# A change to a kernel

A Trainium2 kernel in raw Bass. Each change is traced through the code before it is run; then its result is given, and at the end why.

## The inputs

From the reference program:

~~~python
kernel_name = 'mk_xattn_ffn_d1_seqx_r8_71bc03'
~~~

The reference program's inputs, by name, type and shape:

~~~text
x: float32 [16, 128, 128]
ctx_1024: float32 [16, 128, 128]
L0_xattn_Wq: float32 [8, 64]
L0_xattn_bq: float32 [64]
L0_xattn_Wk: float32 [8, 64]
L0_xattn_bk: float32 [64]
L0_xattn_Wv: float32 [8, 64]
L0_xattn_bv: float32 [64]
L0_xattn_Wo: float32 [1024, 128]
L0_xattn_bo: float32 [128]
L0_ffn_router_w: float32 [128, 8]
L0_ffn_wv: float32 [8, 128, 512]
L0_ffn_sv: float32 [8, 1, 512]
L0_ffn_w: float32 [8, 128, 512]
L0_ffn_s: float32 [8, 1, 512]
L0_ffn_w1: float32 [8, 512, 128]
L0_ffn_s1: float32 [8, 1, 128]
~~~

## The kernel

This version passes the check below. Parts that the changes do not touch are left out, as marked.

~~~python
import math
from contextlib import ExitStack
import concourse.bass as bass
from concourse import mybir
ALU = mybir.AluOpType
ACT = mybir.ActivationFunctionType
AX_X = mybir.AxisListType.X
F32 = mybir.dt.float32
I32 = mybir.dt.int32
U32 = mybir.dt.uint32
P = 128
NT = 16
G = 4
NG = NT // G
H = 16
HD = 8
# ... lines 17 to 29 left out
MID_G = NG - 1
MID = -(-(TOP * TOKENS * MID_G // NG - E * (P - 1)) // P)
# ... lines 32 to 47 left out
def xattn_moe_kernel(nc, x, ctx, Wq, bq, Wk, bk, Wv, bv, Wo, bo, router_w, wv, sv, w, s, w1, s1, out):
    stack = ExitStack()
    with stack:
        def sb(name, shape, dt=F32):
            return stack.enter_context(nc.sbuf_tensor(name, shape, dt))
        def sem(name):
            return stack.enter_context(nc.semaphore(name))
        bank = [stack.enter_context(nc.psum_tensor(f"bank{i}", [P, 512], F32)) for i in range(8)]
# ... lines 56 to 70 left out
        ident = sb("ident", [P, P])
        ones = sb("ones", [P, P])
        before = sb("before", [P, P])
        head_mask = sb("head_mask", [P, H])
# ... lines 75 to 88 left out
        qT_rep = sb("qT_rep", [DK, H, HD])
# ... lines 90 to 96 left out
        q_proj = sb("q_proj", [P, HD + 1, H])
# ... lines 98 to 102 left out
        ctx_ig = sb("ctx_ig", [P, NT, HD, H])
# ... lines 104 to 109 left out
        xnT = sb("xnT", [P, G, P])
        qk = sb("qk", [P, 2, HD, H * H])
        neg_max = sb("neg_max", [P, 2, H])
        scoresT = sb("scoresT", [P, 2, P])
# ... lines 114 to 120 stand in the diff
        mv2 = sb("mv2", [P, NT, 2])
        vtmp2 = sb("vtmp2", [P, G])
        centre2 = sb("centre2", [P, G])
        root_p = sb("root_p", [P, G])
# ... lines 125 to 197 left out
        ld_small, ld_wo, ld_bo, ld_router, ld_sv = (sem(n) for n in (
            "ld_small", "ld_wo", "ld_bo", "ld_router", "ld_sv"))
        ld_x = [sem(f"ld_x{g}") for g in range(NG)]
        ld_ctx = [sem(f"ld_ctx{g}") for g in range(NG)]
        ld_wv, ld_wg, ld_gs, ld_w1, ld_s1 = (sem(n) for n in ("ld_wv", "ld_wg", "ld_gs", "ld_w1", "ld_s1"))
        pool_set = sem("pool_set")
        setup_pe, setup_dve, setup_step = sem("setup_pe"), sem("setup_dve"), sem("setup_step")
        ln1_mv, ln1_rstd, ln1_shift = sem("ln1_mv"), sem("ln1_rstd"), sem("ln1_shift")
        ln1_eps, ln1_centre = sem("ln1_eps"), sem("ln1_centre")
        ln1_stats = sem("ln1_stats")
        ctx_turned = sem("ctx_turned")
        xn_ready, xnT_psum, xnT_ready = sem("xn_ready"), sem("xnT_psum"), sem("xnT_ready")
        q_psum, qk_ready = sem("q_psum"), sem("qk_ready")
        sT_psum, sT_ready = sem("sT_psum"), sem("sT_ready")
        s_psum, max_ready, s_shifted = sem("s_psum"), sem("max_ready"), sem("s_shifted")
        p_ready, sum_ready, inv_ready = (sem(n) for n in ("p_ready", "sum_ready", "inv_ready"))
# ... lines 214 to 220 stand in the diff
            sem(n) for n in ("mv2_ready", "eps2_ready", "rstd2_ready", "centre2_ready", "shift2_ready"))
        xn2_ready, carry_ready, meta_ready = sem("xn2_ready"), sem("carry_ready"), sem("meta_ready")
        rows_ready, xn2T_psum, xn2T_ready, logits_psum = (
            sem(n) for n in ("rows_ready", "xn2T_psum", "xn2T_ready", "logits_psum"))
        logits_shifted, logits_exp, picked_ready, gates_ready, rank_psum, pos_ready = (
            sem(n) for n in ("logits_shifted", "logits_exp", "picked_ready", "gates_ready", "rank_psum", "pos_ready"))
        route_step = sem("route_step")
        scattered = [[sem(f"scattered{g}_{b}") for b in range(2)] for g in range(NG)]
        counts_psum, counts_read, table_step, early_ready, mid_ready, table_ready, spared = (
            sem(n) for n in ("counts_psum", "counts_read", "table_step", "early_ready", "mid_ready", "table_ready", "spared"))
        pool_table, left_ready = sem("pool_table"), sem("left_ready")
        prefilled = [sem(f"prefilled{g}") for g in range(NG)]
        xs_loaded = [sem(f"xs_loaded{b}") for b in range(XB)]
        y_sent = [sem(f"y_sent{b}") for b in range(XB)]
        xsT_psum, xsT_ready, gate_psum, val_psum = (
            sem(n) for n in ("xsT_psum", "xsT_ready", "gate_psum", "val_psum"))
        g_tile_ready, v_tile_ready = sem("g_tile_ready"), sem("v_tile_ready")
        act_ready, hid_ready, y_psum, yo_ready = (sem(n) for n in ("act_ready", "hid_ready", "y_psum", "yo_ready"))
# ... lines 239 to 241 left out
        got_rows = [sem(f"got_rows{n}") for n in range(len(CHUNKS))]
        pair_sum, fin_ready, stored = sem("pair_sum"), sem("fin_ready"), sem("stored")
        cleared, tokens_set, token_step, whose_ready, kept_psum = (
            sem(n) for n in ("cleared", "tokens_set", "token_step", "whose_ready", "kept_psum"))
        POOL_SET, EPS_SET = 17, 8
        SHARES = {3: 4, 4: 4, 6: 6, 7: 4, 8: 4, 10: 6, 11: 4}
        assert sum(SHARES.values()) == E * FC
        AHEAD = 2
        POOL_KEYS = 11
        NORM, LOGITS, PLACES = 6, 7, 8
# ... lines 252 to 258 stand in the diff
            t = g * G + (AHEAD + j - lag)
            if isinstance(t, int) and not 0 <= t < NT:
                return None
            return t, (AHEAD + j - lag) % 2
        def quarter_of(j, lag):
            return (AHEAD + j - lag) % G
        def q_bank(b):
            return bank[1 + 4 * b]
        def group_at(g, j, lag):
            if (AHEAD + j - lag) % G:
                return None
            n = g + (AHEAD + j - lag) // G
            return None if isinstance(n, int) and not 0 <= n < NG else (n,)
# ... lines 272 to 277 left out
        def second_on(t):
            return not isinstance(t, int) or t >= 2
        def first_on(t):
            return not isinstance(t, int) or t >= 1
# ... lines 282 to 284 left out
        def values(eng, t, b, g0, g1):
            many = g1 - g0
            keys = ctx_sb[:, t, :].rearrange("p (g i) -> p g i", g=H)
            return eng.tensor_tensor(pv[:, b, g0:g1, :, :],
                                     probs[:, b, :, g0:g1].rearrange("p h g -> p g h").unsqueeze(3).to_broadcast([P, many, H, HD]),
                                     keys[:, g0:g1, :].unsqueeze(2).to_broadcast([P, many, H, HD]), ALU.mult)
# ... lines 291 to 319 left out
        def experts_of(eng, table, at, many):
            table(eng.tensor_tensor_scan(tile_end[:, :], ones[:, 0:E], n_tiles[:, :], 0.0, ALU.mult, ALU.add))
            table(eng.tensor_tensor(passed[:, 0:many, :], tile_no[:, 0:many, :],
                                    tile_end[:, :].unsqueeze(1).to_broadcast([P, many, E]), ALU.is_ge))
# ... lines 324 to 326 left out
        def jumps_of(eng, table, at, many):
            table(eng.tensor_tensor(jumps[:, 0:many, :], passed[:, 0:many, :],
                                    jump[:, :].unsqueeze(1).to_broadcast([P, many, E]), ALU.mult))
# ... lines 330 to 335 left out
        twice = lambda w: w.unsqueeze(1).to_broadcast([w.shape[0], 2, DK])
        SMALL = ((q9[0:HD, :], Wq), (k9[0:HD, :], Wk), (q9[HD:HD + 1, :], bq.unsqueeze(0)),
                 (v9[0:HD, :].rearrange("p (a v) -> p a v", a=2), twice(Wv)), (k9[HD:HD + 1, :], bk.unsqueeze(0)),
                 (v9[HD:HD + 1, :].rearrange("p (a v) -> p a v", a=2), twice(bv.unsqueeze(0))))
        out_rows = out.rearrange("t p d -> p t d")
        with nc.Block() as block:
            @block.sync
            def _(sp):
# ... lines 344 to 368 left out
                for n in range(NG):
                    rows = blocks[:, n * G * P:(n + 1) * G * P, :].rearrange("e (p r) w -> p e (r w)", p=P)
                    sp.dma_start(rows, pad_rows[:, :, :].rearrange("p r w -> p (r w)").unsqueeze(1).to_broadcast([P, E, G * ROWW])).then_inc(
# ... lines 372 to 380 left out
                for g in range(EARLY_G, MID_G):
# ... lines 382 to 388 left out
                for g in range(MID_G, NG):
# ... lines 390 to 411 left out
            def _(pool):
# ... lines 413 to 418 left out
                built(pool.memset(ident[:, :], 0.0))
                built(pool.affine_select(out=ident[:, :], in_=ident[:, :], compare_op=ALU.not_equal, fill=1.0,
                                         base=0, pattern=[[-1, P]], channel_multiplier=1))
                built(pool.memset(head_mask[:, :], SCALE))
                built(pool.affine_select(out=head_mask[:, :], in_=head_mask[:, :], compare_op=ALU.is_ge, fill=0.0,
                                         base=0, pattern=[[-HD, H]], channel_multiplier=1))
                built(pool.affine_select(out=head_mask[:, :], in_=head_mask[:, :], compare_op=ALU.is_ge, fill=0.0,
                                         base=HD - 1, pattern=[[HD, H]], channel_multiplier=-1))
# ... lines 427 to 463 left out
                def second_rstd(n, first=0, end=G, done=None):
                    done = n + 1 if done is None else done
                    at, of = slice(n * G + first, n * G + end), slice(first, end)
                    pool.wait_ge(mean2_ready, n * G + end)
                    pool.tensor_tensor(centre2[:, of], mv2[:, at, 0], root_p[:, of], ALU.mult).then_inc(centre2_ready, 1)
                    pool.wait_ge(mv2_ready, n * G + end)
                    pool.tensor_tensor(vtmp2[:, of], mv2[:, at, 1], eps[:, of], ALU.add).then_inc(eps2_ready, 1)
                    pool.wait_ge(eps2_ready, done)
                    pool.tensor_tensor(rstd2[:, of], vtmp2[:, of], minus_half[:, of], ALU.pow).then_inc(rstd2_ready, 1)
                    pool.wait_ge(rstd2_ready, done)
                    pool.wait_ge(centre2_ready, done)
                    pool.tensor_tensor(shift2[:, of], centre2[:, of], rstd2[:, of], ALU.mult).then_inc(shift2_ready, 1)
                def step(g, j):
                    a = tile_at(g, j, 1)
                    if a and a[0] < POOL_TILES:
                        t, b = a
                        if t % G == 0:
                            pool.wait_ge(ld_ctx[t // G], 16)
                        pool.wait_ge(p_ready, t + 1)
# ... lines 483 to 489 stand in the diff
                        if a := group_at(g, j, lag):
                            to_send = sends(a[0])
                            if lag in to_send:
                                scatters(a[0], max([0] + [to_send[m] for m in to_send if m < lag]), to_send[lag])
                def scatters(n, first, end):
                    if first == 0:
                        pool.wait_ge(prefilled[n], 16)
                        pool.wait_ge(rows_ready, (n + 2) * TOP)
                        pool.wait_ge(meta_ready, (n + 1) * 2)
                        pool.wait_ge(pos_ready, n + 2)
                    rows, pos = rows_of[set_of(n)], pos_of[set_of(n)]
                    for m in range(first, end):
                        if n == EARLY_G and m and m % 2 == 0:
                            for half in scattered[n]:
                                pool.wait_ge(half, 16 * (m // 2))
                        if n >= MID_G and m >= 2:
                            pool.wait_ge(scattered[n][m % 2], 16 * (m // 2))
                        pool.indirect_dma_start(
                            out=routed[:, :],
                            out_offset=bass.IndirectOffsetOnAxis(ap=pos[:, m % TOP, m // TOP:m // TOP + 1], axis=0),
                            in_=rows[:, m // TOP, m % TOP, :], in_offset=None,
                            bounds_check=last_row).then_inc(scattered[n][m % 2], 16)
# ... lines 512 to 523 left out
                    else:
                        table(pool.tensor_tensor(early[:, 0:E], early_end[:, 1:], early_end[:, 0:E], ALU.subtract))
                        table(pool.tensor_scalar(jump_left[:, :], early[:, 1:E + 1], float(P), float(REGION), ALU.mult, ALU.add))
                    pool.tensor_scalar(left_no[:, :], tile_no[:, 0:LEFT, 0], early[:, 0:1], None,
                                       ALU.add).then_inc(left_ready, 1)
# ... lines 529 to 539 stand in the diff
                def owners(n):
                    c = (SENT + n) % XB
                    pool.wait_ge(xs_loaded[c], 16 * ((SENT + n) // XB + 1))
                    pool.tensor_copy(kept_dest[:, n:n + 1], xs_i[:, c, P:P + 1]).then_inc(token_step, 1)
                    pool.wait_ge(token_step, 2 * n + 1)
# ... lines 545 to 565 left out
            def _(act):
# ... lines 567 to 573 left out
                act.dma_start(out_bias[HD:HD + 1, :], bo.unsqueeze(0)).then_inc(ld_bo, 16)
                act.dma_start(sv_rows[:, :], sv.rearrange("e a (c p) -> (e a c) p", p=P)).then_inc(ld_sv, 16)
                act.dma_start(router[:, :], router_w).then_inc(ld_router, 16)
                def turn(g):
                    at = slice(g * G, g * G + G)
                    act.wait_ge(ld_ctx[g], 16)
                    nc.scalar.copy(ctx_ig[:, at, :, :],
                                   ctx_sb[:, at, :].rearrange("p t (h i) -> p t i h", h=H)).then_inc(ctx_turned, 1)
# ... lines 582 to 589 stand in the diff
                        t, b = a
                        act.wait_ge(sT_psum, t + 1)
                        if first_on(t):
                            act.wait_ge(s_psum, t)
                        nc.scalar.copy(scoresT[:, :, :].rearrange("p c t -> p (c t)"),
                                       bank[2][:, 0:2 * P]).then_inc(sT_ready, 1)
# ... lines 596 to 624 stand in the diff
                    if now == min(SHARES):
                        act.wait_ge(ld_w1, 16)
                        act.wait_ge(sv_ready, 1)
                    first = sum(SHARES[n] for n in SHARES if n < now)
# ... lines 629 to 631 left out
                def first_normed(t):
                    if t % G == 0:
                        act.wait_ge(ln1_shift, t // G + 1)
                    if second_on(t):
# ... lines 636 to 641 stand in the diff
                        act.wait_ge(zT_ready, t - 1)
                    nc.scalar.copy(invT[:, t % 2, :], bank[0][:, P:2 * P]).then_inc(invT_ready, 1)
                def residual(t):
                    act.wait_ge(o_psum, t + 1)
                    nc.scalar.activation(x_sb[:, t, :], bank[4][:, P:2 * P], ACT.Copy,
                                         accum_out=sum2[:, t:t + 1]).then_inc(x2_ready, 1)
# ... lines 648 to 655 left out
                def gates_in(n):
                    rows, gates = rows_of[set_of(n)], gates_of[set_of(n)]
                    act.wait_ge(gates_ready, n + 1)
                    nc.scalar.copy(rows[:, :, :, P + 1], gates[:, :, :]).then_inc(meta_ready, 1)
                def exponentials(t):
                    act.wait_ge(s_shifted, t + 1)
                    if second_on(t):
                        act.wait_ge(pv_pool, t - 1)
# ... lines 664 to 673 left out
                def turned(n):
                    act.wait_ge(xn2T_psum, n + 2)
                    act.wait_ge(logits_psum, n + 1)
                    nc.scalar.copy(xn2T[:, :, :].rearrange("p t n -> p (t n)"), bank[6][:, :]).then_inc(xn2T_ready, 1)
                def rows_but_gates(n):
# ... lines 679 to 683 left out
                    for k in range(TOP):
                        nc.scalar.copy(rows[:, :, k, 0:P], xn2[:, :, :]).then_inc(rows_ready, 1)
                    nc.scalar.copy(rows_i[:, :, :, P], dest[:, bass.ds(n * G, G), :]).then_inc(meta_ready, 1)
                def logits_exponentials(n):
                    act.wait_ge(logits_shifted, n + 1)
                    nc.scalar.activation(r3[:, :, :], r2[:, :, :], ACT.Exp).then_inc(logits_exp, 1)
                def value_weights(t, c):
# ... lines 691 to 698 left out
                    if second_on(t):
                        act.wait_ge(val_psum, t - 1)
                    nc.scalar.copy(v_tile[:, c % 2, :], v_sb[:, bass.ds(at, F)]).then_inc(v_tile_ready, 1)
                def rows_turned(t, c):
                    act.wait_ge(xsT_psum, t + 1)
                    nc.scalar.copy(xsT[:, c % 2, :], bank[0][:, 0:P]).then_inc(xsT_ready, 1)
                def gelu(t, c):
                    act.wait_ge(gate_psum, t + 1)
                    if second_on(t):
# ... lines 708 to 712 left out
                        value_weights(*a[:2])
                        rows_turned(*a[:2])
                    if a := ffn_tile(i, k, 1, (1,)):
                        gelu(*a[:2])
# ... lines 717 to 744 stand in the diff
                normed(NG - 1, 0, G - 1, NG)
                rows_turned(3, 3)
                value_weights(3, 3)
                gelu(2, 2)
# ... lines 749 to 753 left out
                logits_exponentials(NG - 1)
                load_gelu()
# ... lines 756 to 762 left out
                gates_in(NG - 1)
# ... lines 764 to 768 left out
            def _(pe):
                pe.sem_inc(logits_psum, 1)
                pe.sem_inc(xn2T_psum, 1)
                def keep_warm(many, at=bank[7]):
                    for _ in range(many):
                        nc.tensor.matmul(at[:, 0:P], ident[:, :], ident[:, :], start=True, stop=True)
                pe.wait_ge(pool_set, 2)
                keep_warm(9)
                pe.wait_ge(ld_small, 16 * len(SMALL))
                nc.tensor.transpose(bank[0][0:DK, 0:HD + 1], q9[:, :], ident[0:HD + 1, 0:HD + 1])
                nc.tensor.transpose(bank[0][0:DK, 16:17 + HD], k9[:, :], ident[0:HD + 1, 0:HD + 1])
                nc.tensor.transpose(bank[0][:, 32:33 + HD], v9[:, :], ident[0:HD + 1, 0:HD + 1]).then_inc(setup_pe, 1)
                keep_warm(6)
# ... lines 782 to 785 left out
                keep_warm(4)
                pe.wait_ge(setup_dve, 2)
                def value_product():
                    pe.wait_ge(ld_sv, 16)
                    nc.tensor.transpose(bank[6][:, 0:E * FC], sv_rows[:, :], ident[0:E * FC, 0:E * FC])
# ... lines 791 to 796 left out
                def value_turned():
                    pe.wait_ge(setup_dve, 4)
                    nc.tensor.transpose(bank[7][:, 0:P], o_projT[:, :], ident[:, :])
                    nc.tensor.transpose(bank[7][0:HD, P:2 * P], out_biasT[:, :], ident[:, :]).then_inc(setup_pe, 1)
                def step(g, j):
                    t_now = g * G + j
                    if a := tile_at(g, j, -1):
                        t, b = a
                        pe.wait_ge(xnT_ready, t + 1)
                        if second_on(t):
                            pe.wait_ge(qk_ready, t - 1)
                        elif t == 0:
                            pe.wait_ge(setup_dve, 3)
                        nc.tensor.matmul(q_bank(b)[:, 0:P], xnT[:, quarter_of(j, -1), :],
                                         q_proj[:, 0:HD, :].rearrange("p i h -> p (i h)"),
# ... lines 812 to 825 stand in the diff
                            pe.wait_ge(sT_ready, t)
                        pe.wait_ge(qk_ready, t + 1)
                        for c in range(2):
                            part = bank[2][:, c * P:(c + 1) * P]
                            for i in range(HD):
# ... lines 831 to 842 stand in the diff
                            pe.wait_ge(s_shifted, t)
                        nc.tensor.matmul(bank[3][:, 0:H * H], xnT[:, quarter_of(j, 0), :],
                                         q_proj[:, HD, :].unsqueeze(2).to_broadcast([P, H, H]), start=True, stop=False)
                    if a := tile_at(g, j, 0):
                        t, b = a
                        pe.wait_ge(sT_ready, t + 1)
                        for c in range(2):
                            mm = nc.tensor.matmul(bank[3][:, c * P:(c + 1) * P], scoresT[:, c, :], ident[:, :],
                                                  start=False, stop=(c == 1), is_transpose=True)
                        mm.then_inc(s_psum, 1)
                    if a := tile_at(g, j, 2):
                        value_sum(a[0])
                    if a := group_at(g, j, LOGITS):
                        second_turn(a[0])
                    if t_now == EARLY_TABLE:
                        counts(EARLY_G)
                    if isinstance(g, int) and (g, j) == (-1, 3):
# ... lines 860 to 876 stand in the diff
                    if first_on(t):
                        pe.wait_ge(x2_ready, t)
                    for key in range(H):
                        if t == NT - 1 and key == H // 2:
                            pe.wait_ge(pv_dve, NT + 1)
                        mm = nc.tensor.matmul(bank[4][:, 0:P], pv[:, t % 2, key, :, :].rearrange("p h i -> p (h i)"), ident[:, :],
                                              start=(key == 0), stop=(key == H - 1), is_transpose=True)
                    mm.then_inc(zT_psum, 1)
                def output_sum(t):
                    pe.wait_ge(zT_ready, t + 1)
                    o = bank[4][:, P:2 * P]
                    nc.tensor.matmul(o, zT[:, t % 2, :], o_proj[:, :], start=True, stop=False)
                    nc.tensor.matmul(o, bias_col[:, :].to_broadcast([P, P]), ident[:, :], start=False, stop=False,
                                     is_transpose=True)
                    nc.tensor.matmul(o, ident[:, :], x_sb[:, t, :], start=False, stop=True).then_inc(o_psum, 1)
                def second_turn(n):
                    pe.wait_ge(xn2T_ready, n + 1)
                    for m in range(G):
                        pe.wait_ge(xn2_ready, n * G + (m + 1))
                        mm = nc.tensor.transpose(bank[6][:, m * P:m * P + P], xn2[:, m, :], ident[:, :])
                    mm.then_inc(xn2T_psum, 1)
                def router_product(n):
                    pe.wait_ge(xn2T_ready, n + 2)
                    pe.wait_ge(pos_ready, n + 1)
                    if n >= EARLY_G:
                        pe.wait_ge(counts_read, n - EARLY_G + 1)
                    for m in range(G):
                        mm = nc.tensor.matmul(bank[7][:, m * E:m * E + E], xn2T[:, m, :], router[:, :],
                                              start=True, stop=True)
                    mm.then_inc(logits_psum, 1)
                def places(n):
                    pe.wait_ge(picked_ready, n + 1)
                    rank = bank[7][:, 64:64 + G * E]
                    nc.tensor.matmul(rank, before[:, :], picked_at(n), start=True, stop=False)
                    nc.tensor.matmul(rank, ones[:, :], runs[:, :, 0:G].rearrange("p e t -> p t e"),
                                     start=False, stop=True).then_inc(rank_psum, 1)
                def counts(groups):
                    pe.wait_ge(carry_ready, groups)
                    pe.wait_ge(pos_ready, groups + 1)
                    if groups == NG:
                        nc.tensor.matmul(bank[7][:, 128:128 + LEVELS * E], ones[:, :],
                                         runs[:, :, 0:G + 1:G // (LEVELS - 1)].rearrange("p e t -> p t e"),
                                         start=True, stop=True).then_inc(counts_psum, 1)
                    else:
                        nc.tensor.matmul(bank[7][:, 128:128 + E], ones[:, :], carry_at(groups), start=True, stop=True).then_inc(counts_psum, 1)
# ... lines 922 to 926 left out
                def turn_rows(t, c, r):
                    pe.wait_ge(xs_loaded[c % XB], uses(r, c) * 16)
                    if first_on(t):
                        pe.wait_ge(xsT_ready, t)
                    else:
                        pe.wait_ge(invT_ready, NT)
                    nc.tensor.transpose(bank[0][:, 0:P], xs[:, c % XB, 0:P], ident[:, :]).then_inc(xsT_psum, 1)
                def products(t, c, ahead=True, halves=(0, 1)):
# ... lines 935 to 937 left out
                    if second_on(t):
# ... lines 939 to 951 left out
                def down(t, c):
# ... lines 953 to 958 left out
                    elif second_on(t):
# ... lines 960 to 966 left out
                def ffn(i, k):
                    if a := ffn_tile(i, k, 2, (2,)):
                        turn_rows(*a)
                    if a := ffn_tile(i, k, 1, (1,)):
                        products(*a[:2], ahead=k + 1 < XB)
                    if a := ffn_tile(i, k, 0, (0,)):
# ... lines 973 to 992 stand in the diff
                down(1, 1)
                turn_rows(4, 4, 0)
                second_turn(NG - 1)
                products(3, 3)
                router_product(NG - 1)
                down(2, 2)
                turn_rows(5, 5, 0)
                products(4, 4)
                down(3, 3)
                turn_rows(6, 6, 0)
                products(5, 5)
                places(NG - 1)
                down(4, 4)
                ffn_steps(pe, ffn, 4, {5: lambda: counts(NG)})
                nc.tensor.matmul(bank[7][:, 0:LAST * P], ident[:, :], x_sb[:, DONE[-2]:, :].rearrange("p t d -> p (t d)"),
# ... lines 1008 to 1016 left out
            def _(dve):
# ... lines 1018 to 1040 left out
                small(v.tensor_copy(qT_rep[:, :, :], bank[0][0:DK, 0:HD].unsqueeze(1).to_broadcast([DK, H, HD])))
                small(v.tensor_reduce(wq_sum[:, :], bank[0][0:DK, 0:HD], AX_X, ALU.add))
                small(v.tensor_scalar(bq_rep[:, :], bank[0][0:DK, HD:HD + 1].to_broadcast([DK, P]), wq_sum[:, 0:1], None,
# ... lines 1044 to 1054 left out
                small(v.tensor_tensor(q_proj[:, :, :], bank[1][:, 0:HD + 1].unsqueeze(2).to_broadcast([P, HD + 1, H]),
                                      head_mask[:, :].unsqueeze(1).to_broadcast([P, HD + 1, H]), ALU.mult))
                v.scalar_tensor_tensor(q_proj[:, :, :], bank[1][:, 16:17 + HD].unsqueeze(2).to_broadcast([P, HD + 1, H]),
# ... lines 1058 to 1072 left out
                def step(g, j):
                    if a := tile_at(g, j, 0):
                        t, b = a
                        if isinstance(t, int) and t in (0, G):
                            dve.wait_ge(ctx_turned, 1 if t == 0 else NG)
                        dve.wait_ge(q_psum, t + 1)
                        if second_on(t):
                            dve.wait_ge(sT_psum, t - 1)
                        v.tensor_tensor(qk[:, b, :, :].rearrange("p i (h g) -> p i h g", h=H),
# ... lines 1082 to 1089 stand in the diff
                            for n in range(2, NG):
                                statistics(n)
# ... lines 1092 to 1097 stand in the diff
                        sums(a[0])
                    if a := tile_at(g, j, 1):
                        value_share(a[0], first_key(a[0]))
                    if a := group_at(g, j, PLACES):
                        choices(a[0])
                    if g * G + j == EARLY_TABLE + 1:
                        early_counts()
                def maximum(t):
                    b = t % 2
                    dve.wait_ge(s_psum, t + 1)
                    scores = bank[3][:, 0:H * H].rearrange("p (h g) -> p h g", h=H)
                    v.tensor_reduce(neg_max[:, b, :], scores, AX_X, ALU.max, negate=True).then_inc(max_ready, 1)
                    dve.wait_ge(max_ready, t + 1)
                    if second_on(t):
                        dve.wait_ge(p_ready, t - 1)
                    v.tensor_tensor(shifted[:, b, :, :], scores,
                                    neg_max[:, b, :].unsqueeze(2).to_broadcast([P, H, H]), ALU.add).then_inc(s_shifted, 1)
                def value_share(t, first, end=H):
                    dve.wait_ge(p_ready, t + 1)
                    if second_on(t):
                        dve.wait_ge(zT_psum, t - 1)
                    values(v, t, t % 2, first, end).then_inc(pv_dve, 1)
                def sums(t):
                    b = t % 2
                    dve.wait_ge(p_ready, t + 1)
# ... lines 1123 to 1130 stand in the diff
                        v.tensor_copy(bias_col[:, :], bank[6][:, 64:65])
                    dve.wait_ge(zT_psum, t + 1)
                    dve.wait_ge(invT_ready, t + 1)
                    if second_on(t):
                        dve.wait_ge(o_psum, t - 1)
                    v.tensor_tensor(zT[:, t % 2, :], bank[4][:, 0:P], invT[:, t % 2, :], ALU.mult).then_inc(zT_ready, 1)
                def wide(x):
                    return x.unsqueeze(2).to_broadcast
                def choices(n):
                    maxima(n)
                    ranked(n)
                def maxima(n):
                    logits = bank[7][:, 0:G * E].rearrange("p (t e) -> p t e", t=G)
                    dve.wait_ge(logits_psum, n + 2)
                    v.memset(pause_dve[:, 1:2], 0.0)
                    for m in range(G):
                        v.max(top8[:, m, :], logits[:, m, :]).then_inc(route_step, 1)
                    dve.wait_ge(route_step, n * CHAIN + 4)
                    v.tensor_copy(best, top8[:, :, 0]).then_inc(route_step, 1)
                    v.tensor_tensor(r2[:, :, 0:E], logits, wide(top8[:, :, 0])([P, G, E]), ALU.subtract)
                    dve.wait_ge(route_step, n * CHAIN + 5)
                    v.tensor_tensor(r2[:, :, E:], top8[:, :, 0:TOP], wide(best)([P, G, TOP]),
                                    ALU.subtract).then_inc(logits_shifted, 1)
                def ranked(n):
                    logits = bank[7][:, 0:G * E].rearrange("p (t e) -> p t e", t=G)
                    for m in range(G):
                        v.max_index(order[:, m, :], top8[:, m, :], logits[:, m, :]).then_inc(route_step, 1)
                    dve.wait_ge(route_step, n * CHAIN + 9)
                    v.tensor_tensor(pick[:, :, :, :], expert_col.unsqueeze(1).to_broadcast([P, TOP, G, E]),
                                    order[:, :, 0:TOP].rearrange("p t k -> p k t").unsqueeze(3).to_broadcast([P, TOP, G, E]),
                                    ALU.is_equal).then_inc(route_step, 1)
                    dve.wait_ge(route_step, n * CHAIN + 10)
                    v.tensor_reduce(picked_at(n), pick[:, :, :, :].rearrange("p k t e -> p t e k"),
                                    AX_X, ALU.add).then_inc(route_step, 1)
                    dve.wait_ge(route_step, n * CHAIN + 11)
                    v.tensor_tensor_scan(runs[:, :, :].rearrange("p e t -> p (e t)"),
                                         keep[:, :, :].rearrange("p e t -> p (e t)"),
                                         picked_of[n % 2][:, :, :].rearrange("p e t -> p (e t)"),
                                         0.0, ALU.mult, ALU.add).then_inc(picked_ready, 1)
                    v.tensor_reduce(carry_at(n + 1), picked_of[n % 2][:, :, :], AX_X, ALU.add).then_inc(carry_ready, 1)
                def positions(n):
# ... lines 1172 to 1178 left out
                    v.tensor_tensor(slot_of[:, :, :, :], pick[:, :, :, :],
                                    rank.unsqueeze(1).to_broadcast([P, TOP, G, E]), ALU.mult).then_inc(route_step, 1)
                    dve.wait_ge(route_step, n * CHAIN + 12)
                    v.reciprocal(r_inv, r_sum).then_inc(route_step, 1)
# ... lines 1183 to 1195 left out
                def early_counts():
                    dve.wait_ge(counts_psum, 1)
                    v.tensor_tensor(over[:, :, 0:most], in_bank.unsqueeze(2).to_broadcast([P, E, most]),
# ... lines 1199 to 1209 left out
                def mid_table():
                    dve.wait_ge(counts_psum, 2)
                    dve.wait_ge(left_ready, 1)
                    v.tensor_tensor(over[:, :, 0:MID_G * G], in_bank.unsqueeze(2).to_broadcast([P, E, MID_G * G]),
                                    tile_edges[:, :, 1:MID_G * G + 1], ALU.is_ge).then_inc(counts_read, 1)
                    dve.wait_ge(counts_read, 2)
                    table(v.tensor_reduce(n_tiles[:, :], over[:, :, 0:MID_G * G], AX_X, ALU.add))
# ... lines 1217 to 1225 left out
                def late_ends():
                    dve.wait_ge(counts_psum, 3)
                    dve.wait_ge(left_ready, 2)
                    table(v.tensor_tensor(over2[:, :, :, :].rearrange("p a e t -> p (a e) t"),
                                          bank[7][:, 128:128 + LEVELS * E].unsqueeze(2).to_broadcast([P, LEVELS * E, NT]),
                                          tile_edges[:, :, :].unsqueeze(1).to_broadcast([P, LEVELS, E, NT]), ALU.is_gt))
# ... lines 1232 to 1238 left out
                def late_passed():
                    table(v.tensor_tensor(passed2[:, :, :], tile_no[:, 0:LEFT, 0].unsqueeze(2).to_broadcast([P, LEFT, LEVELS * E]),
                                          tile_end2[:, :].unsqueeze(1).to_broadcast([P, LEFT, LEVELS * E]), ALU.is_ge))
# ... lines 1242 to 1246 left out
                def late_offsets():
                    table(v.tensor_tensor(jumps2[:, :, :], passed2[:, :, :],
                                          flat(jump2[:, :, :]).unsqueeze(1).to_broadcast([P, LEFT, LEVELS * E]), ALU.mult))
# ... lines 1250 to 1255 left out
                def gate_weights(t, c):
# ... lines 1257 to 1261 left out
                    if second_on(t):
# ... lines 1263 to 1265 left out
                def hidden(t, c):
                    dve.wait_ge(val_psum, t + 1)
                    dve.wait_ge(act_ready, t + 1)
                    if second_on(t):
                        dve.wait_ge(y_psum, t - 1)
                    v.tensor_tensor(hid[:, c % 2, :], bank[3 + c % 2][:, :], act_sb[:, c % 2, :],
                                    ALU.mult).then_inc(hid_ready, 1)
# ... lines 1273 to 1279 left out
                def ffn(i, k):
                    if a := ffn_tile(i, k, 2, (2,)):
                        gate_weights(*a[:2])
                    if a := ffn_tile(i, k, 1, (1,)):
                        hidden(*a[:2])
                    if a := ffn_tile(i, k, 0, (0,)):
                        gated(*a[:2])
                for t in STEADY:
                    step(t // G, t % G)
# ... lines 1289 to 1306 stand in the diff
                gate_weights(3, 3)
                hidden(2, 2)
                gated(1, 1)
                gate_weights(4, 4)
                hidden(3, 3)
                maxima(NG - 1)
                gated(2, 2)
                gate_weights(5, 5)
                ranked(NG - 1)
                gate_weights(6, 6)
                hidden(4, 4)
                gated(3, 3)
                positions(NG - 1)
                hidden(5, 5)
# ... lines 1321 to 1361 left out
~~~

## The check

Each version is built for the chip and then run in the instruction-level simulator with its race detector on. The run must end, and the outputs must be finite and agree with the reference within bounds. A version can fail by a data race, a semaphore race, a deadlock, NaN or inf, wrong values, a read of memory that it has not written, or a refusal by the build. The simulator fills memory that was never written with NaN and refuses most reads of bytes that still belong to an earlier tile.

## Change 1, to the kernel above

~~~diff
--- before.py
+++ after.py
@@ -114,7 +114,8 @@
         shifted = sb("shifted", [P, 2, H, H])
         probs = sb("probs", [P, 2, H, H])
         rowsum = sb("rowsum", [P, 2, H])
-        rowinv = sb("rowinv", [P, 2, H, HD])
+        rowinv = sb("rowinv", [P, 2, H])
+        inv_wide = sb("inv_wide", [P, 2, P])
         pv = sb("pv", [P, 2, H, H, HD])
         zT = sb("zT", [P, 2, P])
         invT = sb("invT", [P, 2, P])
@@ -214,7 +215,7 @@
         pv_pool, pv_dve = sem("pv_pool"), sem("pv_dve")
         zT_psum, zT_ready, o_psum, x2_ready = (sem(n) for n in ("zT_psum", "zT_ready", "o_psum", "x2_ready"))
         sv_ready, bias_psum = sem("sv_ready"), sem("bias_psum")
-        inv_psum, invT_ready = sem("inv_psum"), sem("invT_ready")
+        wide_ready, inv_psum, invT_ready = sem("wide_ready"), sem("inv_psum"), sem("invT_ready")
         w1_scaled = sem("w1_scaled")
         mean2_ready = sem("mean2_ready")
         mv2_ready, eps2_ready, rstd2_ready, centre2_ready, shift2_ready = (
@@ -252,7 +253,9 @@
         EARLY_TABLE = EARLY_G * G + 3
         POOL_TILES = NT - 1
         def first_key(t):
-            return POOL_KEYS if t < POOL_TILES else 0
+            if t >= POOL_TILES:
+                return 0
+            return POOL_KEYS if t < PLACES - 1 else POOL_KEYS - 2
         def sends(n):
             return {9: 2, 10: 3, 11: 5, 12: G * TOP} if n < EARLY_G - 1 else {9: 2, 11: G * TOP}
         def tile_at(g, j, lag):
@@ -483,7 +486,7 @@
                         pool.wait_ge(pv_dve, t + 1)
                         if second_on(t):
                             pool.wait_ge(zT_psum, t - 1)
-                        values(pool, t, b, 0, POOL_KEYS).then_inc(pv_pool, 1)
+                        values(pool, t, b, 0, first_key(t)).then_inc(pv_pool, 1)
                     if a := group_at(g, j, NORM):
                         second_rstd(a[0])
                     for lag in range(PLACES + 1, PLACES + 1 + G):
@@ -529,11 +532,10 @@
                 for t in STEADY:
                     step(t // G, t % G)
                 left_table(False)
+                second_rstd(NG - 1, 0, G - 1, NG)
                 scatters(NG - 2, 0, 2)
-                second_rstd(NG - 1, 0, G - 1, NG)
-                scatters(NG - 2, 2, 4)
                 second_rstd(NG - 1, G - 1, G, NG + 1)
-                scatters(NG - 2, 4, 6)
+                scatters(NG - 2, 2, 6)
                 left_table(True)
                 scatters(NG - 2, 6, G * TOP)
                 scatters(NG - 1, 0, G * TOP)
@@ -582,8 +584,18 @@
                 def load_gelu():
                     nc.scalar.activation(pause_act[:, :], eps[:, 0:1], ACT.Gelu_apprx_tanh)
                 def step(g, j):
+                    if a := tile_at(g, j, -2):
+                        t, b = a
+                        act.wait_ge(xnT_psum, t + 1)
+                        if t >= G:
+                            act.wait_ge(s_psum, t - (G - 1))
+                        nc.scalar.copy(xnT[:, quarter_of(j, -2), :], bank[0][:, 0:P]).then_inc(xnT_ready, 1)
+                    if a := tile_at(g, j, 3):
+                        inverse_turned(a[0])
                     if a := tile_at(g, j, 1):
                         exponentials(a[0])
+                    if a := tile_at(g, j, 2):
+                        inverse_wide(a[0])
                     if a := group_at(g, j, PLACES):
                         turned(a[0])
                     if a := tile_at(g, j, 0):
@@ -596,29 +608,22 @@
                     for n, turns in enumerate(((-1, 0), (-1, 3), (0, 0), (0, 1))):
                         if (g, j) == turns:
                             turn(n)
+                    if a := tile_at(g, j, 3):
+                        residual(a[0])
                     if a := group_at(g, j, LOGITS):
                         normed(a[0], 0, G // 2)
                     if a := tile_at(g, j, 3):
-                        residual(a[0])
                         second_mean(a[0])
                         second_squares(a[0])
                     if a := group_at(g, j, LOGITS):
                         normed(a[0], G // 2)
-                    if a := tile_at(g, j, 2):
-                        inverse_turned(a[0])
+                    if a := tile_at(g, j, -3):
+                        first_normed(a[0])
                     if a := group_at(g, j, PLACES):
                         logits_exponentials(a[0])
                         rows_but_gates(a[0])
-                    if a := tile_at(g, j, -2):
-                        t, b = a
-                        act.wait_ge(xnT_psum, t + 1)
-                        if t >= G:
-                            act.wait_ge(s_psum, t - (G - 1))
-                        nc.scalar.copy(xnT[:, quarter_of(j, -2), :], bank[0][:, 0:P]).then_inc(xnT_ready, 1)
                     if g * G + j in SHARES:
                         value_scales(g * G + j)
-                    if a := tile_at(g, j, -3):
-                        first_normed(a[0])
                     if a := group_at(g, j, PLACES + 1):
                         gates_in(a[0])
                 def value_scales(now):
@@ -636,6 +641,12 @@
                         act.wait_ge(xnT_psum, t - 1)
                     nc.scalar.activation(xn[:, t % 2, :], x_sb[:, t, :], ACT.Identity, scale=rstd[:, t:t + 1],
                                          bias=shift[:, t:t + 1]).then_inc(xn_ready, 1)
+                def inverse_wide(t):
+                    act.wait_ge(inv_ready, t + 1)
+                    if second_on(t):
+                        act.wait_ge(inv_psum, t - 1)
+                    nc.scalar.copy(inv_wide[:, t % 2, :].rearrange("p (h i) -> p h i", h=H),
+                                   rowinv[:, t % 2, :].unsqueeze(2).to_broadcast([P, H, HD])).then_inc(wide_ready, 1)
                 def inverse_turned(t):
                     act.wait_ge(inv_psum, t + 1)
                     if second_on(t):
@@ -717,28 +728,31 @@
                 first_normed(0)
                 for t in STEADY:
                     step(t // G, t % G)
+                inverse_turned(NT - 3)
                 exponentials(NT - 1)
+                inverse_wide(NT - 2)
                 turned(NG - 2)
                 residual(NT - 3)
+                inverse_wide(NT - 1)
+                inverse_turned(NT - 2)
                 second_mean(NT - 3)
                 second_squares(NT - 3)
-                inverse_turned(NT - 2)
+                logits_exponentials(NG - 2)
+                inverse_turned(NT - 1)
                 rows_but_gates(NG - 2)
-                logits_exponentials(NG - 2)
                 residual(NT - 2)
                 second_mean(NT - 2)
                 second_squares(NT - 2)
-                inverse_turned(NT - 1)
+                load_gelu()
                 value_weights(0, 0)
-                load_gelu()
-                gates_in(NG - 2)
                 rows_turned(0, 0)
-                residual(NT - 1)
                 rows_turned(1, 1)
                 value_weights(1, 1)
+                residual(NT - 1)
                 gelu(0, 0)
                 second_mean(NT - 1)
                 second_squares(NT - 1)
+                gates_in(NG - 2)
                 rows_turned(2, 2)
                 value_weights(2, 2)
                 gelu(1, 1)
@@ -812,14 +826,20 @@
                                          start=True, stop=True).then_inc(q_psum, 1)
                     if isinstance(g, int) and (g, j) == (-1, AHEAD):
                         value_product()
+                    if a := group_at(g, j, PLACES + 1):
+                        places(a[0])
                     if a := tile_at(g, j, -2):
                         t, b = a
+                        if t >= 6:
+                            pe.wait_ge(invT_ready, t - 5)
                         pe.wait_ge(xn_ready, t + 1)
                         if first_on(t):
                             pe.wait_ge(xnT_ready, t)
                         nc.tensor.transpose(bank[0][:, 0:P], xn[:, b, :], ident[:, :]).then_inc(xnT_psum, 1)
                         if isinstance(t, int) and t < 2:
                             keep_warm(2)
+                    if a := tile_at(g, j, 3):
+                        turn_inverse(a[0])
                     if a := tile_at(g, j, 0):
                         t, b = a
                         if first_on(t):
@@ -831,12 +851,10 @@
                                 mm = nc.tensor.matmul(part, qk[:, b, i, c * P:(c + 1) * P], ident[:, :],
                                                       start=(i == 0), stop=(i == HD - 1), is_transpose=True)
                         mm.then_inc(sT_psum, 1)
-                    if a := group_at(g, j, PLACES + 1):
-                        places(a[0])
+                    if a := group_at(g, j, PLACES):
+                        router_product(a[0])
                     if a := tile_at(g, j, 3):
                         output_sum(a[0])
-                    if a := group_at(g, j, PLACES):
-                        router_product(a[0])
                     if a := tile_at(g, j, 0):
                         t, b = a
                         if first_on(t):
@@ -860,17 +878,17 @@
                         value_turned()
                     if isinstance(g, int) and (g, j) == (0, G - 1):
                         pe.wait_ge(ld_router, 16)
+                def turn_inverse(t):
+                    pe.wait_ge(wide_ready, t + 1)
+                    if first_on(t):
+                        pe.wait_ge(invT_ready, t)
+                    nc.tensor.transpose(bank[0][:, P:2 * P], inv_wide[:, t % 2, :], ident[:, :]).then_inc(inv_psum, 1)
                 def value_sum(t):
                     if not first_on(t):
                         pe.wait_ge(sv_ready, 1)
                         pe.wait_ge(ld_bo, 16)
                         nc.tensor.matmul(bank[6][:, 64:65], out_bias[:, :], ones[0:HD + 1, 0:1],
                                          start=True, stop=True).then_inc(bias_psum, 1)
-                    pe.wait_ge(inv_ready, t + 1)
-                    if first_on(t):
-                        pe.wait_ge(invT_ready, t)
-                    nc.tensor.transpose(bank[0][:, P:2 * P], rowinv[:, t % 2, :, :].rearrange("p h i -> p (h i)"),
-                                        ident[:, :]).then_inc(inv_psum, 1)
                     pe.wait_ge(pv_dve, t + 1)
                     if t < POOL_TILES:
                         pe.wait_ge(pv_pool, t + 1)
@@ -973,20 +991,23 @@
                         down(*a[:2])
                 for t in STEADY:
                     step(t // G, t % G)
+                turn_inverse(NT - 3)
                 output_sum(NT - 3)
                 router_product(NG - 2)
+                turn_inverse(NT - 2)
                 value_sum(NT - 2)
-                places(NG - 2)
+                turn_inverse(NT - 1)
                 output_sum(NT - 2)
-                keep_warm(9, bank[5])
+                keep_warm(12, bank[5])
+                turn_rows(0, 0, 0)
                 value_sum(NT - 1)
-                counts(MID_G)
-                turn_rows(0, 0, 0)
-                output_sum(NT - 1)
                 turn_rows(1, 1, 0)
                 products(0, 0)
+                output_sum(NT - 1)
+                places(NG - 2)
                 turn_rows(2, 2, 0)
                 products(1, 1)
+                counts(MID_G)
                 down(0, 0)
                 turn_rows(3, 3, 0)
                 products(2, 2)
@@ -1082,8 +1103,6 @@
                                         q_bank(b)[:, 0:P].rearrange("p (i h) -> p i h", i=HD).unsqueeze(3).to_broadcast([P, HD, H, H]),
                                         ctx_ig[:, t, :, :].unsqueeze(2).to_broadcast([P, HD, H, H]),
                                         ALU.mult).then_inc(qk_ready, 1)
-                    if a := tile_at(g, j, 3):
-                        z_scaled(a[0])
                     if a := tile_at(g, j, 1):
                         if a[0] == 0:
                             projection_parts()
@@ -1092,6 +1111,8 @@
                         maximum(a[0])
                         if a[0] == 1:
                             output_projection()
+                    if a := tile_at(g, j, 3):
+                        z_scaled(a[0])
                     if a := group_at(g, j, PLACES + 1):
                         positions(a[0])
                     if a := tile_at(g, j, 2):
@@ -1123,8 +1144,8 @@
                     v.tensor_reduce(rowsum[:, b, :], probs[:, b, :, :], AX_X, ALU.add).then_inc(sum_ready, 1)
                     dve.wait_ge(sum_ready, t + 1)
                     if second_on(t):
-                        dve.wait_ge(zT_psum, t - 1)
-                    v.reciprocal(rowinv[:, b, :, :], rowsum[:, b, :].unsqueeze(2).to_broadcast([P, H, HD])).then_inc(inv_ready, 1)
+                        dve.wait_ge(wide_ready, t - 1)
+                    v.reciprocal(rowinv[:, b, :], rowsum[:, b, :]).then_inc(inv_ready, 1)
                 def z_scaled(t):
                     if t == 0:
                         dve.wait_ge(bias_psum, 1)
@@ -1289,18 +1310,19 @@
                 maximum(NT - 1)
                 z_scaled(NT - 3)
                 sums(NT - 2)
+                sums(NT - 1)
+                maxima(NG - 2)
                 early_table()
-                choices(NG - 2)
-                sums(NT - 1)
                 z_scaled(NT - 2)
                 value_share(NT - 1, 0, H // 2)
                 value_share(NT - 1, H // 2)
-                positions(NG - 2)
                 gate_weights(0, 0)
+                ranked(NG - 2)
                 z_scaled(NT - 1)
                 gate_weights(1, 1)
+                positions(NG - 2)
+                hidden(0, 0)
                 mid_table()
-                hidden(0, 0)
                 gate_weights(2, 2)
                 hidden(1, 1)
                 gated(0, 0)
~~~

### Trace

1. Hunks in diff order.
- `rowinv` shrinks to [P,2,H]; `inv_wide` [P,2,P] is new.
- Semaphore `wide_ready` is new.
- `first_key` gives 11, then 9 from tile 7, and 0 for the last tile; the pool uses `first_key(t)`.
- Pool tail: `second_rstd` and `scatters` are reordered.
- ACT step: the `xnT` copy (bank 0, columns 0:P) moves to the front; `inverse_turned` (bank 0, P:2P) moves to lag 3; `inverse_wide` is added at lag 2; `residual` and `first_normed` move.
- `inverse_wide` is defined. The ACT tail is reordered.
- PE step: `places` moves up; an `invT_ready` wait is added before the xn transpose; `turn_inverse` at lag 3 follows it; `router_product` precedes `output_sum`.
- `turn_inverse` is split out of `value_sum`. The PE tail is reordered.
- DVE: `z_scaled` comes after `maximum`; `sums` writes a narrow reciprocal; the tail is reordered.

2. Storage and shapes. `rowinv` goes from 1024 to 128 bytes a partition and `inv_wide` adds 1024, so growth is 128 bytes. The copy's output [P,16,8] and its broadcast input [P,16,8] agree, in SBUF, on ScalarE. `sums` writes `rowinv[:, b, :]` before `.then_inc(inv_ready, 1)`, and `inverse_wide` waits `inv_ready, t + 1`. Nothing is read unwritten.

3. Slot reuse. `sums(t)` overwrites `rowinv[b]`, last read by `inverse_wide(t-2)`; `dve.wait_ge(wide_ready, t - 1)` needs exactly that copy. `inverse_wide(t)` overwrites `inv_wide[t%2]`, last read by transpose t-2; `act.wait_ge(inv_psum, t - 1)` covers it. For t=2 both values are 1. These close.

4. Key shares. For t=6 the pool writes keys 0..10 and DVE 11..15; for t=7 the pool writes 0..8 and DVE 9..15. `value_share(a[0], first_key(a[0]))` uses the same function, so no key is missed or doubled. Tile 15 belongs wholly to DVE.

5. Tile numbers per step. With now = g*G+j: lag -2 is now+4, lag -1 now+3, lag 0 now+2, lag 1 now+1, lag 2 now, lag 3 now-1. At now=6 ACT copies xnT(10), runs `inverse_turned(5)`, `exponentials(7)`, then `inverse_wide(6)`. PE transposes xn(10) and then calls `turn_inverse(5)`.

6. Does a cycle arise in the steady loop? PE's xn(10) needs `xn_ready` 11, from `first_normed(10)` in ACT step 5, and `invT_ready` 5, from `inverse_turned(4)` in ACT step 5. `turn_inverse(5)` needs `wide_ready` 6, from ACT step 5. DVE `z_scaled(5)` needs `invT_ready` 6 from early ACT step 6, and `sums(6)` then feeds `inverse_wide(6)`. `exponentials(7)` needs `maximum(7)`, which now precedes `z_scaled`. Every dependency points backwards. `router_product` waits on `turned`, behind `inverse_wide`; the DVE work that feeds it needs no later PE instruction. No cycle.

7. Bank 0, first direction: can PE write xn(10) into columns 0:P while ACT still reads inverse 4 from P:2P? The new `pe.wait_ge(invT_ready, t - 5)` asks for 5, which is inverse 4 read. At t=6, now=2, it asks for 1, inverse 0. Closed. For t=4 and 5 no inverse has been transposed yet.

8. Bank 0, second direction: can PE write inverse 5 into P:2P while ACT reads xn(10) from 0:P? ACT's read begins after `act.wait_ge(xnT_psum, t + 1)`, value 11, incremented by the xn(10) transpose. The next PE writer of bank 0 is `nc.tensor.transpose(bank[0][:, P:2 * P], inv_wide[:, t % 2, :], ...)`, whose waits are `wide_ready, t + 1` = 6 and `invT_ready, t` = 5. Value 6 comes from `inverse_wide(5)` in ACT step 5; value 5 from `inverse_turned(4)` in ACT step 5. Both precede ACT step 6's xnT(10) copy. No wait demands `xnT_ready` 11 in between. Since both can already hold, PE may run the second transpose right behind the first, just as xn(10)'s completion releases ACT's read.

9. Was it ordered before? The old ACT order was `inverse_turned(now)` and then the xnT copy, while PE issued xn(now+4) and later the inverse transpose of now. The wait on `inv_psum` in `inverse_turned` held both ACT reads until both PE writes had completed, and the next xn transpose waited for `xnT_ready`. Moving the copy to the front of ACT's step removed that protection.

10. Do disjoint columns excuse it? The Trainium skill's PSUM page says that a TensorE write and a ScalarE read of one bank and quadrant collide at any address in that bank, and that the hardware does not stall. Both accesses cover all 128 partitions of bank 0. Elsewhere the code orders by bank: `value_sum` waits `x2_ready, t` before writing bank 4 columns 0:P, though `residual` reads P:2P. First trip of the new overlap: now=1, xn(5) against `turn_inverse(0)`; it recurs up to now=11, xn(15) against inverse 10.

11. PE tail. `turn_inverse(13)`, `(14)`, `(15)` each wait for the previous `invT_ready`, and `turn_rows(0,0,0)` waits `invT_ready, NT`, so bank 0 is ordered there. `output_sum(15)` now follows `products(0, 0)`; the waits inside `products` are left out, so whether one of them needs `residual(15)` cannot be settled here.

12. Other tails. `places(2)` precedes `counts(3)`, whose `pos_ready` 4 comes from `positions(2)`, placed in DVE before `mid_table`. `maxima(2)` and `ranked(2)` keep their `route_step` totals: 4, then 5, then 9. ACT's `gates_in(2)` follows `residual(15)`, and PE issues `output_sum(15)` before `places(2)`. The pool needs tiles 12 to 14 of `mean2_ready` before `scatters(2,0,2)`, and ACT produces these before `gates_in`. No cycle in the printed lines.

13. Weighing. Slot reuse, shapes and printed waits hold. The bank 0 overlap of step 8 has no ordering on any schedule, is first met in the first steady steps, and is close in time because the two PE transposes are adjacent. The unseen `products` waits are only a possibility and come later. The forecast is a PSUM bank conflict between PE's `turn_inverse` write and ACT's `xnT` copy.

Verdict before the run: it fails with a data race (chance of passing: 14 in 100).

### Result

The version failed with a data race.

~~~text
PsumBankConflict: PSUM bank conflict (core 0): Activation READ(bank0) and the earlier PE WRITE(bank0) both use PSUM bank 0, partitions 0-31, and nothing orders them: the earlier instruction is PE instruction #125 and engine Activation is only synchronized with PE instructions through #124.
Prior Instruction I-2596 :  PE Matmult wait:S[wide_ready]>=1 out=[dt.float32@bank0_set+128:[[512, 128], [1, 128]]] in=[dt.float32@ident_set:[[128, 128], [1, 128]], dt.float32@inv_wide_set:[[256, 128], [1, 128]]] start_tensor_calc=True stop_tensor_calc=True is_transpose=True tile_size=(128, 128) tile_position=(0, 0)  update:S[inv_psum]++1
Current Instruction I-1173 : ACT TensorCopy wait:S[s_psum]>=2 out=[dt.float32@xnT_set+128:[[512, 128], [1, 128]]] in=[dt.float32@bank0_set:[[512, 128], [1, 128]]]  update:S[xnT_ready]++1
~~~

## Trying a fix

Step 8 found this fault. PE #125, I-2596 with `wide_ready` >= 1, is `turn_inverse(0)`; I-1173 with `s_psum` >= 2 is ACT's `xnT` copy of tile 5. Synchronization through #124 covers only the transpose before. `turn_inverse(t)` must await `xnT_ready` t + 6.

~~~diff
--- before.py
+++ after.py
@@ -880,4 +880,5 @@
                         pe.wait_ge(ld_router, 16)
                 def turn_inverse(t):
+                    pe.wait_ge(xnT_ready, min(t + 6, NT))
                     pe.wait_ge(wide_ready, t + 1)
                     if first_on(t):
~~~

Before `turn_inverse(t)`, PE has issued the transpose of tile t + 5, whose copy opens the same ACT step and raises `xnT_ready` to t + 6. That copy waits only for earlier `s_psum` counts, so no cycle follows; `min` caps the count at 16 for the last inverses. The existing `invT_ready` wait closes the other direction. The main risk is a fault the first one hid: the left-out waits of `products` against the later `output_sum(NT - 1)`. Chance of passing: 77 in 100.

The patched version passed the check.

The patched version passed, which confirms the order in the simulator; it was not run on a chip. The patch cures the fault and gives up the overlap of the inverse transpose with ACT's `xnT` copy. Moving the copy back behind `inverse_turned` would also order them, but would take back the change's move of the copy to the front of ACT's step. The forecast's "waits only for earlier `s_psum` counts" is false: the copy also waits `xnT_psum, t + 1`, met by the transpose already issued.

## Why change 1 failed

The rule is in the Trainium skill's PSUM page: TensorE and ScalarE must not use one PSUM bank and quadrant at once, whatever the columns.

Before the change, `inverse_turned` ran ahead of the copy in ACT's step, and its `inv_psum` wait kept the copy clear of PE's inverse transpose.

By the page the version could fail on a chip too, if the two accesses overlap in time: `PSUM_COLLISION`, with colliding reads mostly returning wrong data (not run).

The trace in hindsight. The forecast was right. Step 8 decided it, with step 10 giving the bank rule and the first trip. Step 9 names the lost `inv_psum` protection correctly.

Recounted: 128 bytes of growth, 11 and 9 keys at tiles 6 and 7, `invT_ready` 1 at tile 6, last pair xn(15) with inverse 10 at now=11. Step 11 left `products` open because its waits are left out, and step 12 spoke for printed lines only; `positions` is partly left out. The patched version differs from the failing one by the added wait alone, so in the simulator those tails do not deadlock.

To carry over. When a copy out of a PSUM bank is moved ahead of another read of that bank on the same engine, check whether the later read's semaphore wait was what kept the copy clear of the next TensorE write into that bank, disjoint columns included.
